# A change to a kernel

A Trainium2 kernel in raw Bass. Each change is traced through the code before it is run; then its result is given, and at the end why.

## The inputs

From the reference program:

~~~python
kernel_name = 'mk_decoder_preln_d2_seqx_r8_d2a8e2'
~~~

The reference program's inputs, by name, type and shape:

~~~text
x: float32 [16, 128, 128]
ctx_512: float32 [16, 120, 64]
L0_attn_W_in: float32 [128, 512]
L0_attn_W_delta: float32 [256, 256]
L0_attn_b_delta: float32 [256]
L0_attn_W_B: float32 [256, 16]
L0_attn_W_C: float32 [256, 16]
L0_attn_A_log: float32 [256, 16]
L0_attn_D_param: float32 [256]
L0_attn_W_out: float32 [256, 128]
L0_xattn_Wq: float32 [128, 128]
L0_xattn_bq: float32 [128]
L0_xattn_Wk: float32 [64, 128]
L0_xattn_bk: float32 [128]
L0_xattn_Wv: float32 [64, 128]
L0_xattn_bv: float32 [128]
L0_ffn_w_router: float32 [128, 8]
L0_ffn_w1: float32 [8, 128, 256]
L0_ffn_w3: float32 [8, 128, 256]
L0_ffn_w2: float32 [8, 256, 128]
L0_ffn_sw1: float32 [128, 256]
L0_ffn_sw3: float32 [128, 256]
L0_ffn_sw2: float32 [256, 128]
L1_attn_omega: float32 [1, 1, 256]
L1_attn_Win: float32 [512, 128]
L1_attn_Wl: float32 [256, 256]
L1_attn_bl: float32 [256]
L1_attn_Wv: float32 [256, 256]
L1_attn_bv: float32 [256]
L1_attn_Wout: float32 [128, 256]
L1_xattn_Wq: float32 [128, 128]
L1_xattn_bq: float32 [128]
L1_xattn_Wk: float32 [64, 128]
L1_xattn_bk: float32 [128]
L1_xattn_Wv: float32 [64, 128]
L1_xattn_bv: float32 [128]
L1_xattn_Wo: float32 [128, 128]
L1_xattn_bo: float32 [128]
L1_ffn_gate_wi: float32 [128, 512]
L1_ffn_gate_bi: float32 [512]
L1_ffn_gate_wo: float32 [512, 128]
L1_ffn_gate_bo: float32 [128]
L1_ffn_exp_wi: float32 [8, 128, 512]
L1_ffn_exp_bi: float32 [8, 512]
L1_ffn_exp_wo: float32 [8, 512, 128]
L1_ffn_exp_bo: float32 [8, 128]
~~~

## The kernel

This version passes the check below. Parts that the changes do not touch are left out, as marked.

~~~python
import numpy as np
import concourse.bass as bass
from concourse import mybir
from contextlib import ExitStack
F32 = mybir.dt.float32
BF16 = mybir.dt.bfloat16
F32R = mybir.dt.float32r
ALU = mybir.AluOpType
ACT = mybir.ActivationFunctionType
AX = mybir.AxisListType
P = 128
B, T, D = 16, 128, 128
N = B * T
GB = 4
NG = B // GB
GT = GB * T
DI = 256
HI = DI // P
NS = 16
LK, DC = 120, 64
E = 8
H0 = 256
M0 = H0 // P
H1 = 512
M1 = H1 // P
NH, DK = 16, 8
HQ = 4
EPS = 1e-5
SELU_L = 1.0507009873554805
SELU_A = 1.6732632423543772
SELU_LA = SELU_L * SELU_A
NLN = 6
EB = 8
UR = 8
def decoder_program(nc, a, out):
    with ExitStack() as ctx:
        def sb(name, shape, dt=F32):
            return ctx.enter_context(nc.sbuf_tensor(name, shape, dt))
        def sem(name):
            return ctx.enter_context(nc.semaphore(name))
        ps = ctx.enter_context(nc.psum_tensor("ps", [P, 8, GT], F32))
        X = sb("X", [P, B, D])
        LN = sb("LN", [P, 2, N])
# ... lines 44 to 51 left out
        ones = sb("ones", [P, P])
# ... lines 53 to 64 left out
        lm = sb("lm", [P, 2, 2, HI, B])
        grec = sb("grec", [P, 2, HI, B])
        rrec = sb("rrec", [P, HI, B])
        sdot = sb("sdot", [P, B])
        acc = sb("acc", [P, B])
# ... lines 70 to 84 left out
        with nc.sbuf_tensor("R", [P, 4, 2, 2 * GT], F32) as R:
# ... lines 86 to 89 left out
        with nc.sbuf_tensor("G", [P, 6, HI, N], F32) as G:
# ... lines 91 to 95 left out
        S = {}
# ... lines 97 to 113 left out
            def __init__(self, eng, s):
                self.eng, self.s, self.n = eng, s, 0
            def __call__(self, ins):
                self.n += 1
                ins.then_inc(self.s, 1)
                self.eng.wait_ge(self.s, self.n)
        block = ctx.enter_context(nc.Block())
        SPLIT = (0, 2, 3, 5)
        PARTS = ((0, 0), (0, 1), (1, 0))
# ... lines 123 to 127 left out
        GBUF = lambda i: G[:, i, :, :]
# ... lines 129 to 141 left out
        hidr = G[:, 4, :, :].rearrange("p h (s n) -> p (h s) n", n=2 * GT)
        pair = G[:, 5, 0, :].rearrange("p (k b e f) -> p k b e f", k=2, b=B, e=E)
        gl = G[:, 3, 0, :].rearrange("p (b d) -> p b d", b=B)
        top = G[:, 3, 1, 0:B * 8].rearrange("p (b k) -> p b k", b=B)
        cwT = G[0:E, 5, 1, :].rearrange("p (b t) -> p b t", b=B)
        xi, z1, lam, vv, nb, ww = (GBUF(i) for i in range(6))
        vb = LN[:]
        vw = R[:, 1:3, :, :].rearrange("p h s n -> p h (s n)")
        rvv = R[:, 3, :, :].rearrange("p s n -> p (s n)")
        col = lambda t, k: (t - k % 4) * (B // 4)
        sq = LN
        k1T = R[:, 1, :, :].rearrange("p s n -> p (s n)")[:, 0:B * LK].rearrange("p (b k) -> p b k", b=B)
        khl = R[:, 2:4, :, :].rearrange("p i s n -> p i (s n)")[:, :, 0:B * LK].rearrange("p i (b k) -> p i b k", b=B)
        v1S = G[:, 1, 0, :].rearrange("p (b d) -> p b d", b=B)
        p1 = G[:, 2, 0, 0:NH * LK].rearrange("p (h k) -> p h k", h=NH)
        e1 = G[:, 2, 1, 0:NH * LK].rearrange("p (h k) -> p h k", h=NH)
        n1 = G[:, 3, 0, 0:NH * LK].rearrange("p (h k) -> p h k", h=NH)
        n1T = G[:, 3, 1, :].rearrange("p (h q) -> p h q", h=NH)
        vz = G[:, 4, 0, 0:2 * HQ * P].rearrange("p (s j c) -> p s j c", s=2, j=HQ)
        oT = G[:, 4, 1, 0:P]
        bo_b = G[:, 4, 1, P:2 * P]
        def bank(i, n=1):
            return ps[:, i:i + n, :]
        @block.sync
        def _(sp):
# ... lines 167 to 171 left out
            def load(s, pairs):
                for name, src in pairs:
                    sp.dma_start(w[name][:], src).then_inc(S[s], 16)
            load("w_mamba", (("W_in", tiles(a["W_in"])), ("W_delta", half(a["W_delta"])), ("b_delta", a["b_delta"]),
                             ("W_BC", half(a["W_BC"])), ("A_log", half(a["A_log"])), ("D_param", a["D_param"]),
# ... lines 177 to 183 left out
            load("w_gate", (("gate_wi", tiles(a["gate_wi"])), ("gate_bi", a["gate_bi"]),
                            ("gate_wo", half(a["gate_wo"])), ("gate_bo", row(a["gate_bo"])),
                            ("exp_bi", a["exp_bi"]), ("exp_bo", a["exp_bo"])))
            def expert0(slot, s, w1, w3, w2):
                sp.dma_start(ew0[:, slot, 0, :], w1).then_inc(S[s], 16)
                sp.dma_start(ew0[:, slot, 1, :], w3).then_inc(S[s], 16)
                sp.dma_start(ew0[:, slot, 2, :].rearrange("p (m n) -> p m n", m=M0), half(w2)).then_inc(S[s], 16)
            expert0(0, "w_e0a", a["w1"][0], a["w3"][0], a["w2"][0])
            expert0(1, "w_e0b", a["w1"][1], a["w3"][1], a["w2"][1])
            for e in range(2, E + 1):
# ... lines 194 to 196 left out
                else:
                    expert0(0, "w_e0a", a["sw1"], a["sw3"], a["sw2"])
            def expert1(slot, s, e):
                sp.dma_start(ew1[:, slot, 0, :], a["exp_wi"][e]).then_inc(S[s], 16)
                sp.dma_start(ew1[:, slot, 1, :].rearrange("p (m n) -> p m n", m=M1), half(a["exp_wo"][e])).then_inc(S[s], 16)
# ... lines 202 to 211 left out
        def _(pool):
            step = Chain(pool, S["pool_step"])
            gp = nc.gpsimd
            def ln_scale(i, groups=range(NG)):
                for g in groups:
                    pool.wait_ge(S["ln_stats"], i * NG + g + 1)
                    step(gp.tensor_tensor(rstd[:, gb(g)], small[:, 0, gb(g)], mhalf[:, gb(g)], ALU.pow))
                    gp.tensor_tensor(shift[:, gb(g)], nmean[:, gb(g)], rstd[:, gb(g)], ALU.mult).then_inc(S["ln_scale"], 1)
            def split(n, src):
                step(gp.tensor_copy(whl[:, wslot(n), 0], src))
                gp.tensor_tensor(whl[:, wslot(n), 1], src, whl[:, wslot(n), 0].bitcast(F32), ALU.subtract).then_inc(S["w_split"], 1)
# ... lines 223 to 235 left out
            for r in range(P // 32):
# ... lines 237 to 239 left out
                step(gp.affine_select(out=part, in_=part, compare_op=ALU.is_ge, fill=0.0, base=DK - 1,
                                      pattern=[[DK, HQ]], channel_multiplier=-1))
            gp.memset(cw1[:], 0.0).then_inc(S["const_rest"], 1)
            for g in range(NG):
                pool.wait_ge(S["dl_done"], 2 * g + 2)
                for n in range(NS):
                    i, j = g * NS + n, n % 2
                    pool.wait_ge(S["b_copied"], i + 1)
                    if i >= 2:
                        pool.wait_ge(S["scanned"], i - 1)
                    gp.tensor_tensor(
                        dBu[:, j, :].rearrange("p (h n) -> p h n", h=HI), duT[:, :, gcols(g)],
                        Bsb[:, i % 4:i % 4 + 1, :].broadcast_to([P, HI, GT]), ALU.mult).then_inc(S["drive"], 1)
            step(gp.memset(nones[:], -1.0))
            ln_scale(1)
            def split_e0(e):
                pool.wait_ge(S["w_e0b" if e % 2 else "w_e0a"], 48 * (e // 2 + 1))
                if e >= 2:
                    pool.wait_ge(S["up_mm"], M0 * NG * (e - 1))
                split(N_E0 + e, ew0[:, e % 2, 0:2].rearrange("p w n -> p (w n)"))
            split_e0(0)
            split_e0(1)
            ln_scale(2)
            for e in range(2, E + 1):
                split_e0(e)
            pool.wait_ge(S["w_lru"], 16 * 6)
            pool.wait_ge(S["up_mm"], M0 * NG * E)
            split(N_WIN1, w["Win1"][:].rearrange("p m n -> p (m n)"))
            ln_scale(3)
            tok = lambda buf, g: buf[:, :, gcols(g)].rearrange("p h (b t) -> p h b t", b=GB)
            for g in range(NG):
                for buf, src, ready in ((vb, nb, "vv_read"), (vw, ww, "w_done")):
                    pool.wait_ge(S[ready], g + 1)
                    if buf is vb:
                        pool.wait_ge(S["nb_done"], g + 1)
                    gp.memset(tok(buf, g)[:, 0, :, 0:1], 0.0)
                    gp.tensor_tensor(tok(buf, g)[:, :, :, 1:T], tok(vv, g)[:, :, :, 1:T], tok(src, g)[:, :, :, 0:T - 1],
                                     ALU.mult).then_inc(S["dots_in"], 1)
                    pool.wait_ge(S["dots_in"], 2 * g + (1 if buf is vb else 2))
                    gp.tensor_tensor(tok(buf, g)[:, 0, :, 1:T], tok(buf, g)[:, 0, :, 1:T], tok(buf, g)[:, 1, :, 1:T], ALU.add)\
                        .then_inc(S["dots_sum"], 1)
            at = lambda buf, t: buf.rearrange("p h (b t) -> p h b t", b=B)[:, :, :, bass.ds(t, 1)].rearrange("p h b o -> p h (b o)")
            def add_drive(t, k):
                pool.wait_ge(S["r_lm"], t)
                gp.tensor_tensor(grec[:, k % 2], lm[:, (k - 1) % 2, 0], at(nb, t), ALU.subtract).then_inc(S["r_g"], 1)
            with pool.Fori(0, T - 2 * UR + 1, UR) as t0:
                for k in range(1, UR + 1):
                    add_drive(t0 + k, k)
            for t in range(T - UR + 1, T):
                add_drive(t, t % UR)
            ln_scale(4)
            pool.wait_ge(S["d_out"], NG)
            step(gp.memset(vz, 0.0))
            pool.wait_ge(S["hk_ev"], NG)
            gp.tensor_tensor(khl[:, 1].bitcast(F32R), k1T, khl[:, 0], ALU.subtract).then_inc(S["hk_split"], 1)
            def keys(b):
                if b >= 2:
                    pool.wait_ge(S["hs_mm"], 2 * (b - 1))
                for i in range(2):
                    ins = gp.tensor_tensor(kz[:, b % 2, i, :].rearrange("p (j k) -> p j k", j=HQ),
                                           khl[:, i, b, :].unsqueeze(1).broadcast_to([P, HQ, LK]),
                                           hmask[:].unsqueeze(2).broadcast_to([P, HQ, LK]), ALU.mult)
                ins.then_inc(S["kz_ready"], 1)
            pool.wait_ge(S["hk_split"], 1)
            keys(0)
            pool.wait_ge(S["bo_ev"], 1)
            pool.wait_ge(S["ln_xn"], 5 * NG)
            gp.tensor_tensor(X[:], X[:], bo_b.unsqueeze(1).broadcast_to([P, B, D]), ALU.add).then_inc(S["bo_add"], 1)
            for b in range(B):
                if b + 1 < B:
                    keys(b + 1)
                if b >= 2:
                    pool.wait_ge(S["ho_mm"], b - 1)
                for j in range(HQ):
                    ins = gp.tensor_copy(vz[0:LK, b % 2, j].rearrange("p (r i d) -> p r i d", r=4, i=HQ)[:, :, j, :],
                                         v1S[0:LK, b, :].rearrange("p (r i d) -> p r i d", r=4, i=HQ)[:, :, j, :])
                ins.then_inc(S["vz_ready"], 1)
                for q in range(2):
                    hh = slice(8 * q, 8 * q + 8)
                    pool.wait_ge(S["hs_inv"], 2 * b + q + 1)
                    if b:
                        pool.wait_ge(S["ht_mm"], 2 * b - 1 + q)
                    if q == 0 and b % GB == GB - 2 and b > GB:
                        ln_scale(5, (b // GB - 1,))
                    gp.tensor_tensor(n1[:, hh, :], e1[:, hh, :], small[:, 3, hh].unsqueeze(2).broadcast_to([P, 8, LK]), ALU.mult)\
                        .then_inc(S["hs_norm"], 1)
            pool.wait_ge(S["w_gate"], 16 * 6)
            split(N_GATE, w["gate_wi"][:].rearrange("p m n -> p (m n)"))
            def split_e1(e):
                pool.wait_ge(S["w_e1b" if e % 2 else "w_e1a"], 32 * (e // 2 + 1))
                if e >= 2:
                    pool.wait_ge(S["up1_mm"], M1 * NG * (e - 1))
                elif e == 1:
                    pool.wait_ge(S["gu_mm"], M1 * NG)
                split(N_E1 + e, ew1[:, e % 2, 0])
            ln_scale(5, (NG - 1,))
# ... lines 336 to 338 left out
        def _(act):
            sc = nc.scalar
            step = Chain(act, S["act_step"])
            def normalize(i, g):
                act.wait_ge(S["ln_scale"], i * NG + g + 1)
                for b in range(g * GB, (g + 1) * GB):
                    ins = sc.activation(xn[:, b, :], X[:, b, :], ACT.Identity, scale=rstd[:, b:b + 1], bias=shift[:, b:b + 1])
                ins.then_inc(S["ln_xn"], 1)
            def copy_xnT(i, g):
                act.wait_ge(S["ln_tr"], i * NG + g + 1)
                src = bank(ln_bank(i, g))[:, 0, :]
                if i == 2:
                    sc.copy(xnT[:, gcols(g)], src)
                sc.copy((xhl[:, 0] if i in SPLIT else xnT)[:, gcols(g)], src).then_inc(S["ln_xnT"], 1)
            def layer_norm(i):
                for g in range(NG + 1):
                    if g < NG:
                        normalize(i, g)
                    if g:
                        copy_xnT(i, g - 1)
# ... lines 359 to 384 left out
            for g in range(NG):
                act.wait_ge(S["dl_exp"], g + 1)
                sc.activation(tmpT[:, :, gcols(g)], tmpT[:, :, gcols(g)], ACT.Ln, bias=1.0).then_inc(S["dl_ln"], 1)
            def b_copy(i):
                act.wait_ge(S["b_bcast"], i + 1)
                if i >= 4:
                    act.wait_ge(S["drive"], i - 3)
                sc.copy(Bsb[:, i % 4, :], bank(4)[:, 0, :]).then_inc(S["b_copied"], 1)
            b_copy(0)
            b_copy(1)
            for g in range(NG):
                act.wait_ge(S["dl_done"], 2 * g + 1)
                for n in range(NS):
                    i, j = g * NS + n, n % 2
                    if i + 2 < NG * NS:
                        b_copy(i + 2)
                    if i >= 2:
                        act.wait_ge(S["scanned"], i - 1)
                    for m in range(HI):
                        sc.activation(
                            bank(2 * j + m)[:, 0, :].rearrange("p (b t) -> p b t", b=GB)[:, :, 1:T],
                            dT[:, m, gcols(g)].rearrange("p (b t) -> p b t", b=GB)[:, :, 1:T], ACT.Exp,
                            scale=negA[:, m, n:n + 1]).then_inc(S["decay"], 1)
            def keys_and_values(i, k_copy, v_copy):
                for g in range(NG):
                    normalize(i, g)
                    k_copy(g)
                    if g:
                        copy_xnT(i, g - 1)
                        v_copy(g - 1)
                copy_xnT(i, NG - 1)
                v_copy(NG - 1)
            def k0_copy(g):
                act.wait_ge(S["k_mm"], g + 1)
                sc.copy(kT[:, gb(g), :], bank(4 + g)[:, 0, 0:GB * LK].rearrange("p (b k) -> p b k", b=GB)).then_inc(S["k_ev"], 1)
            def v0_copy(g):
                act.wait_ge(S["v_mm"], g + 1)
                sc.copy(vS[0:LK, gb(g), :], bank(4 + g)[0:LK, 0, :].rearrange("p (b d) -> p b d", b=GB)).then_inc(S["v_ev"], 1)
# ... lines 423 to 435 left out
                for m in range(M0):
                    k = M0 * i + m
                    act.wait_ge(S["up_mm"], k + 1)
                    if i >= 2:
                        act.wait_ge(S["hid0"], k + 1 - 2 * M0)
                    sc.activation(sh[:, i % 2, m * GT:(m + 1) * GT], bank(m)[:, 0, :], ACT.Silu).then_inc(S["silu0"], 1)
                if i == 1:
                    act.wait_ge(S["rt_sub"], 1)
                    sc.activation(router[:, 1, :, :], router[:, 0, :, :], ACT.Exp).then_inc(S["rt_exp"], 1)
            layer_norm(3)
            act.wait_ge(S["coef_done"], 1)
            def xz_copy(g):
                for m in range(4):
                    act.wait_ge(S["xz_mm"], 4 * g + m + 1)
                    sc.copy((xi if m < HI else z1)[:, m % HI, gcols(g)], bank(4 + m)[:, 0, :]).then_inc(S["xz_ev"], 1)
            xz_copy(0)
            xz_copy(1)
            for g in range(NG):
                for m in range(HI):
                    act.wait_ge(S["l_mm"], HI * g + m + 1)
                    sc.activation(lam[:, m, gcols(g)], bank(m)[:, 0, :], ACT.Sigmoid, bias=w["bl"][:, m:m + 1])\
                        .then_inc(S["l_ev"], 1)
                for m in range(HI):
                    act.wait_ge(S["l_ev"], HI * g + m + 1)
                    sc.activation(lam[:, m, gcols(g)], lam[:, m, gcols(g)], ACT.Exp, scale=coef[:, 2, m:m + 1])\
                        .then_inc(S["lam_done"], 1)
# ... lines 462 to 467 left out
            def k1_copy(g):
                act.wait_ge(S["hk_mm"], g + 1)
                for dst in (k1T, khl[:, 0].bitcast(F32R)):
                    ins = sc.copy(dst[:, gb(g), :], bank(4 + g)[:, 0, 0:GB * LK].rearrange("p (b k) -> p b k", b=GB))
                ins.then_inc(S["hk_ev"], 1)
            def v1_copy(g):
                act.wait_ge(S["hv_mm"], g + 1)
                sc.copy(v1S[0:LK, gb(g), :], bank(4 + g)[0:LK, 0, :].rearrange("p (b d) -> p b d", b=GB)).then_inc(S["hv_ev"], 1)
# ... lines 476 to 482 left out
            def head_out_copy(b):
                act.wait_ge(S["ho_mm"], b + 1)
                if b:
                    act.wait_ge(S["hw_mm"], b)
                for r in range(4):
                    rows = slice(32 * r, 32 * r + 32)
                    ins = sc.copy(oT[rows, :], bank(6)[rows, 0, r * T:(r + 1) * T])
                ins.then_inc(S["ho_ev"], 1)
# ... lines 491 to 513 left out
            def selu(i, slot, banks, lin_bias, exp_bias, mm_s, act_s):
                for m in range(M1):
                    act.wait_ge(S[mm_s], M1 * i + m + 1)
                    sc.activation(G[:, 0, slot, m * GT:(m + 1) * GT], banks[:, m, :], ACT.Exp, bias=exp_bias[m])
                    sc.activation(G[:, 1, slot, m * GT:(m + 1) * GT], banks[:, m, :], ACT.Relu, bias=lin_bias[m],
                                  scale=SELU_L).then_inc(S[act_s], 1)
# ... lines 520 to 533 left out
        def _(dve):
            v = nc.vector
            step = Chain(dve, S["dve_step"])
            def ln_stats(i, g):
                bs = range(g * GB, (g + 1) * GB)
                for b in bs:
                    ins = v.bn_stats(stats[:, b, :], X[:, b, :])
                step(ins)
                for b in bs:
                    ins = v.bn_aggr(mv[:, b, :], stats[:, b, :])
                step(ins)
                v.tensor_scalar(nmean[:, gb(g)], mv[:, gb(g), 0], -1.0, None, ALU.mult)
                v.tensor_scalar(small[:, 0, gb(g)], mv[:, gb(g), 1], EPS, None, ALU.add).then_inc(S["ln_stats"], 1)
            def ln_lower(i, g):
                dve.wait_ge(S["ln_xnT"], i * NG + g + 1)
                v.tensor_tensor(xhl[:, 1, gcols(g)], bank(ln_bank(i, g))[:, 0, :], xhl[:, 0, gcols(g)].bitcast(F32),
                                ALU.subtract).then_inc(S["ln_lo"], 1)
            def layer_norm(i, complete):
                for g in range(NG + 2):
                    if g < NG:
                        complete(g)
                        ln_stats(i, g)
                    if g >= 2 and i in SPLIT:
                        ln_lower(i, g - 2)
# ... lines 558 to 572 left out
            def x_ready(g):
                dve.wait_ge(S[f"x_in{g}"], 16)
                if g == NG - 1:
                    dve.wait_ge(S["w_upper"], 1)
                    v.tensor_tensor(whl[:, wslot(0), 1], w["W_in"][:].rearrange("p m n -> p (m n)"),
                                    whl[:, wslot(0), 0].bitcast(F32), ALU.subtract).then_inc(S["w_split"], 1)
# ... lines 579 to 583 left out
            def bc_split(g):
                dve.wait_ge(S["bc_mm"], g + 1)
                psBC = bank(4 + g)[0:2 * NS, 0, :]
                rem = yT[0:2 * NS, 0, gcols(g)]
                mid = yT[0:2 * NS, 1, gcols(g)].bitcast(BF16)[:, 0:GT]
                step(v.tensor_copy(bc3[0:32, gcols(g)], psBC))
                step(v.tensor_tensor(rem, psBC, bc3[0:32, gcols(g)], ALU.subtract))
                step(v.tensor_copy(mid, rem))
                v.tensor_copy(bc3[32:64, gcols(g)], mid)
                v.tensor_tensor(bc3[64:96, gcols(g)], rem, mid, ALU.subtract).then_inc(S["bc_split"], 1)
            def relu_delta(g):
                for m in range(HI):
                    dve.wait_ge(S["dl_abs"], HI * g + m + 1)
                    v.tensor_scalar(dT[:, m, gcols(g)], bank(2 * (g % 2) + m)[:, 0, :], w["b_delta"][:, m:m + 1], 0.0,
                                    ALU.add, ALU.max).then_inc(S["dl_relu"], 1)
            def delta_and_drive(g):
                dve.wait_ge(S["dl_ln"], g + 1)
                dve.wait_ge(S["dl_relu"], HI * (g + 1))
                v.tensor_tensor(dT[:, :, gcols(g)], dT[:, :, gcols(g)], tmpT[:, :, gcols(g)], ALU.add).then_inc(S["dl_done"], 1)
                dve.wait_ge(S["dl_done"], 2 * g + 1)
                v.tensor_tensor(duT[:, :, gcols(g)], dT[:, :, gcols(g)], uT[:, :, gcols(g)], ALU.mult).then_inc(S["dl_done"], 1)
# ... lines 605 to 615 left out
            def scan(i):
                j = i % 2
                if i >= 2:
                    dve.wait_ge(S["hc"], i - 1)
                dve.wait_ge(S["decay"], HI * i + HI)
                dve.wait_ge(S["drive"], i + 1)
                v.tensor_tensor_scan(hst[:, j, :], bank(2 * j, 2).rearrange("p h n -> p (h n)"), dBu[:, j, :], 0.0,
                                     ALU.mult, ALU.add).then_inc(S["scanned"], 1)
            def gate_y(g):
                dve.wait_ge(S["y_acc"], (g + 1) * NS)
                v.tensor_tensor(yT[:, :, gcols(g)], bank(6, 2), zT[:, :, gcols(g)], ALU.mult).then_inc(S["y_gated"], 1)
# ... lines 627 to 643 left out
            def add_out(done, res):
                def complete(g):
                    dve.wait_ge(S[done], g + 1)
                    v.tensor_tensor(X[:, gb(g), :], X[:, gb(g), :], bank(g)[:, 0, :].rearrange("p (b d) -> p b d", b=GB),
                                    ALU.add).then_inc(S[res], 1)
                    dve.wait_ge(S[res], g + 1)
                return complete
# ... lines 651 to 662 left out
            def add_attended(g):
                dve.wait_ge(S["sc_exp"], GB * (g + 1))
                step(v.reciprocal(small[:, 3, gb(g)], small[:, 2, gb(g)]))
                dve.wait_ge(S["pv_mm"], g + 1)
                for b in range(GB):
                    bi = g * GB + b
                    v.scalar_tensor_tensor(X[:, bi, :], bank(g)[:, 0, b * D:(b + 1) * D], small[:, 3, bi:bi + 1], X[:, bi, :],
                                           ALU.mult, ALU.add).then_inc(S["pv_res"], 1)
                dve.wait_ge(S["pv_res"], GB * (g + 1))
            layer_norm(2, add_attended)
            def choose_experts():
                dve.wait_ge(S["rt_mm"], 1)
                lg = bank(7)[:, 0, 0:B * E].rearrange("p (b e) -> p b e", b=B)
                step(v.tensor_reduce(small[:, 1, :], lg, AX.X, ALU.max))
                v.tensor_tensor(router[:, 0], lg, small[:, 1, :].unsqueeze(2).broadcast_to([P, B, E]), ALU.subtract)\
                    .then_inc(S["rt_sub"], 1)
                dve.wait_ge(S["rt_exp"], 1)
                choose(router[:, 1], cw0[:, :, 0:E]).then_inc(S["rt_cw"], 1)
                dve.wait_ge(S["rt_cw"], 1)
            def add_expert(i, cw, e, dn, rs):
                g = i % NG
                dve.wait_ge(S[dn], i + 1)
                for b in range(GB):
                    bi = g * GB + b
                    ins = v.scalar_tensor_tensor(X[:, bi, :], bank(4 + i % 2)[:, 0, b * D:(b + 1) * D], cw[:, bi, e:e + 1],
                                                 X[:, bi, :], ALU.mult, ALU.add)
                ins.then_inc(S[rs], 1)
            for i in range((E + 1) * NG + 1):
                if i < (E + 1) * NG:
                    if i >= 2:
                        dve.wait_ge(S["down0"], i - 1)
                    for m in range(M0):
                        dve.wait_ge(S["silu0"], M0 * i + m + 1)
                        v.tensor_tensor(hidr[:, i % 2, m * GT:(m + 1) * GT], sh[:, i % 2, m * GT:(m + 1) * GT],
                                        bank(2 + m)[:, 0, :], ALU.mult).then_inc(S["hid0"], 1)
                    if i == 1:
                        choose_experts()
# ... lines 700 to 710 left out
            def shift_v(g):
                dve.wait_ge(S["dots_in"], 2 * (g + 1))
                v.tensor_tensor(tok(vv, g)[:, :, :, 0:T - 1], tok(vv, g)[:, :, :, 1:T], tok(lam, g)[:, :, :, 0:T - 1],
                                ALU.mult).then_inc(S["vl_done"], 1)
            for g in range(NG):
                for m in range(HI):
# ... lines 717 to 721 left out
                v.scalar_tensor_tensor(nb[:, :, gcols(g)], lam[:, :, gcols(g)], 1.0, xi[:, :, gcols(g)], ALU.subtract,
                                       ALU.mult).then_inc(S["nb_done"], 1)
                dve.wait_ge(S["vv_mm"], g + 1)
                v.reciprocal(rvv[:, gcols(g)], bank(3)[:, 0, :]).then_inc(S["vv_read"], 1)
                dve.wait_ge(S["vv_read"], g + 1)
                step(v.scalar_tensor_tensor(ww[:, :, gcols(g)], vv[:, :, gcols(g)], -2.0,
                                            rvv[:, gcols(g)].unsqueeze(1).broadcast_to([P, HI, GT]), ALU.mult, ALU.mult))
                v.tensor_tensor(ww[:, :, gcols(g)], ww[:, :, gcols(g)], lam[:, :, gcols(g)], ALU.mult).then_inc(S["w_done"], 1)
                if g:
                    shift_v(g - 1)
            shift_v(NG - 1)
            at = lambda buf, t: buf.rearrange("p h (b t) -> p h b t", b=B)[:, :, :, bass.ds(t, 1)].rearrange("p h b o -> p h (b o)")
            lamvl = G[:, 2:4, :, :]
            def to_next(t, k):
                src = lamvl.rearrange("p i h (b t) -> p i h b t", b=B)[:, :, :, :, bass.ds(t + 1, 1)]
                h = at(xi, t).unsqueeze(1).broadcast_to([P, 2, HI, B])
                return v.tensor_tensor(lm[:, k % 2], src.rearrange("p i h b o -> p i h (b o)"), h, ALU.mult)
            def advance(t, k, last=False):
                slot = lambda first: ps[:, first + k % 4, bass.ds(col(t, k), B)]
                dve.wait_ge(S["r_dot"], t)
                v.tensor_tensor(sdot[:], slot(0), acc[:], ALU.add).then_inc(S["r_s"], 1)
                dve.wait_ge(S["r_s"], t)
                v.tensor_tensor(rrec[:], at(ww, t), sdot[:].unsqueeze(1).broadcast_to([P, HI, B]), ALU.mult)\
                    .then_inc(S["r_r"], 1)
                dve.wait_ge(S["r_r"], t)
                dve.wait_ge(S["r_g"], t)
                v.tensor_tensor(at(xi, t), rrec[:], grec[:, k % 2], ALU.add).then_inc(S["r_h"], 1)
                if not last:
                    nxt = ps[:, 4 + (k + 1) % 4, bass.ds(col(t + 1, k + 1), B)]
                    v.tensor_tensor(acc[:], nxt, sdot[:], ALU.mult).then_inc(S["r_acc"], 1)
                    dve.wait_ge(S["r_h"], t)
                    to_next(t, k).then_inc(S["r_lm"], 1)
                    dve.wait_ge(S["r_acc"], t)
            dve.wait_ge(S["vl_done"], NG)
            step(v.memset(acc[:], 0.0))
            to_next(0, 0).then_inc(S["r_lm"], 1)
            with dve.Fori(0, T - 2 * UR + 1, UR) as t0:
                for k in range(1, UR + 1):
                    advance(t0 + k, k)
            for t in range(T - UR + 1, T):
                advance(t, t % UR, last=t == T - 1)
            dve.wait_ge(S["r_h"], T - 1)
            dve.wait_ge(S["z_silu"], HI)
            for g in range(NG):
                v.tensor_tensor(nb[:, :, gcols(g)], xi[:, :, gcols(g)], z1[:, :, gcols(g)], ALU.mult).then_inc(S["g1_ready"], 1)
            layer_norm(4, add_out("d_out", "d_res"))
            for g in range(NG):
                dve.wait_ge(S["hq_ev"], g + 1)
                v.scalar_tensor_tensor(qhl[:, 1, gcols(g)], bank(4 + g)[:, 0, :], w["bq1"][:, 0:1], qhl[:, 0, gcols(g)].bitcast(F32),
                                       ALU.add, ALU.subtract).then_inc(S["hq_lo"], 1)
            def head_sums(b, q):
                hh = slice(8 * q, 8 * q + 8)
                dve.wait_ge(S["hs_exp"], 2 * b + q + 1)
                step(v.tensor_reduce(small[:, 2, hh], e1[:, hh, :], AX.X, ALU.add))
                if b:
                    dve.wait_ge(S["hs_norm"], 2 * b - 1 + q)
                v.reciprocal(small[:, 3, hh], small[:, 2, hh]).then_inc(S["hs_inv"], 1)
            for b in range(B + 2):
# ... lines 780 to 796 left out
                if b >= 2:
                    c = b - 2
                    dve.wait_ge(S["hw_mm"], c + 1)
                    if c == 0:
                        dve.wait_ge(S["bo_add"], 1)
                    v.tensor_tensor(X[:, c, :], X[:, c, :], bank(7)[:, 0, 0:P], ALU.add).then_inc(S["hw_res"], 1)
                    if c % GB == GB - 1:
                        dve.wait_ge(S["hw_res"], c + 1)
# ... lines 805 to 808 left out
            v.tensor_scalar(ebs[:, 0, :], w["gate_bi"][:], SELU_L, None, ALU.mult)
            v.tensor_scalar(ebs[:, 1:, :], w["exp_bi"][:], SELU_L, None, ALU.mult).then_inc(S["coef_sp"], 1)
            def selu_sum(i, slot, a_s, h_s):
                for q in range(2):
                    half = slice(q * GT * M1 // 2, (q + 1) * GT * M1 // 2)
                    dve.wait_ge(S[a_s], M1 * i + (q + 1) * M1 // 2)
                    step(v.tensor_scalar(G[:, 0, slot, half], G[:, 0, slot, half], 1.0, 1.0, ALU.min, ALU.subtract))
                    ins = v.scalar_tensor_tensor(G[:, 2, slot, half], G[:, 0, slot, half], SELU_LA, G[:, 1, slot, half], ALU.mult,
                                                 ALU.add)
                ins.then_inc(S[h_s], 1)
# ... lines 819 to 865 left out
        def _(pe):
            mm = nc.tensor.matmul
            def transpose_xn(i, g):
                pe.wait_ge(S["ln_xn"], i * NG + g + 1)
                for b in range(GB):
                    ins = nc.tensor.transpose(bank(ln_bank(i, g))[:, 0, b * T:(b + 1) * T], xn[:, g * GB + b, :], ident[:])
                ins.then_inc(S["ln_tr"], 1)
            def down(i, ks, lhs, rhs, o, width=D):
                for b in range(GB):
                    for k in range(ks):
                        ins = mm(bank(o)[:, 0, b * width:(b + 1) * width], lhs(k, b), rhs(k), start=k == 0, stop=k == ks - 1)
                return ins
            def up(out, n, m, g):
                for k, (i, j) in enumerate(PARTS):
                    ins = mm(out, whl[:, wslot(n), i, m * P:(m + 1) * P], xhl[:, j, gcols(g)], start=k == 0, stop=k == 2)
                return ins
# ... lines 882 to 911 left out
            def broadcast(bank_i, r, g, s):
                mm(bank(bank_i)[:, 0, :], sel[:, r, :], bc3[:, gcols(g)],
                   start=True, stop=True).then_inc(S[s], 1)
            def b_row(i):
                if i:
                    pe.wait_ge(S["b_copied"], i)
                broadcast(4, i % NS, i // NS, "b_bcast")
            def c_row(i):
                if i:
                    pe.wait_ge(S["hc"], i)
                broadcast(5, i % NS + NS, i // NS, "c_bcast")
            def y_sum(i):
                pe.wait_ge(S["hc"], i + 1)
                for m in range(HI):
                    ins = mm(bank(6 + m)[:, 0, :], ident[:], hC[:, i % 2, m * GT:(m + 1) * GT], start=False,
                             stop=i % NS == NS - 1, skip_group_check=True)
                ins.then_inc(S["y_acc"], 1)
            for i in range(3):
                b_row(i)
            for i in range(NG * NS):
                g, n = divmod(i, NS)
                c_row(i)
                if i + 3 < NG * NS:
                    b_row(i + 3)
                if n == 1:
                    if g:
                        pe.wait_ge(S["y_gated"], g)
                    for m in range(HI):
                        mm(bank(6 + m)[:, 0, :], diagD[:, m, :], uT[:, m, gcols(g)], start=True, stop=False, skip_group_check=True)
                if i:
                    y_sum(i - 1)
            y_sum(NG * NS - 1)
            for g in range(NG):
                pe.wait_ge(S["y_gated"], NG)
# ... lines 946 to 948 left out
            for g in range(NG):
                mm(bank(4 + g)[:, 0, 0:GB * LK], w["Wk0"][:], w["ctxT"][:, gb(g), :].rearrange("p b k -> p (b k)"),
                   start=True, stop=True).then_inc(S["k_mm"], 1)
            for g in range(NG):
                transpose_xn(1, g)
# ... lines 954 to 957 left out
            for g in range(NG):
                pe.wait_ge(S["v_ev"], g + 1)
                pe.wait_ge(S["ln_xnT"], NG + g + 1)
                mm(bank(4 + g)[:, 0, :], w["Wq0"][:], xnT[:, gcols(g)], start=True, stop=True).then_inc(S["q_mm"], 1)
            for g in range(NG):
                pe.wait_ge(S["q_ev"], g + 1)
# ... lines 964 to 986 left out
            for i in range((E + 1) * NG + 1):
# ... lines 988 to 999 left out
                        up(bank(2 + m)[:, 0, :], N_E0 + e, M0 + m, g).then_inc(S["up_mm"], 1)
                if i >= 1:
                    c = i - 1
                    pe.wait_ge(S["hid0"], M0 * (c + 1))
                    if c >= 2:
                        pe.wait_ge(S["res0"], c - 1)
                    sl = (c // NG) % 2
                    down(c, M0, lambda k, b: hidr[:, c % 2, k * GT + b * T:k * GT + (b + 1) * T],
                         lambda k: ew0[:, sl, 2, k * D:(k + 1) * D], 4 + c % 2).then_inc(S["down0"], 1)
            for g in range(NG):
                transpose_xn(3, g)
            pe.wait_ge(S["w_lru"], 16 * 6)
            pe.wait_ge(S["w_split"], N_WIN1 + 1)
            def xz(g):
                pe.wait_ge(S["ln_lo"], 2 * NG + g + 1)
                if g == 0:
                    pe.wait_ge(S["res0"], (E + 1) * NG)
                for m in range(4):
                    if g:
                        pe.wait_ge(S["xz_ev"], 4 * g - 3 + m)
                    up(bank(4 + m)[:, 0, :], N_WIN1, m, g).then_inc(S["xz_mm"], 1)
            def lam_or_v(g, wt, banks, done, freed):
                for m in range(HI):
                    if freed[m][1] > 0:
                        pe.wait_ge(S[freed[m][0]], freed[m][1])
                    for k in range(HI):
                        ins = mm(bank(banks[m])[:, 0, :], wt[:, k, m * P:(m + 1) * P], xi[:, k, gcols(g)],
                                 start=k == 0, stop=k == HI - 1)
                    ins.then_inc(S[done], 1)
            def v_dot_v(g):
                pe.wait_ge(S["sq_done"], g + 1)
                if g:
                    pe.wait_ge(S["vv_read"], g)
                for k in range(HI):
                    ins = mm(bank(3)[:, 0, :], ones[:], sq[:, k, gcols(g)], start=k == 0, stop=k == HI - 1)
                ins.then_inc(S["vv_mm"], 1)
            xz(0)
            xz(1)
            for g in range(NG):
                pe.wait_ge(S["xz_ev"], 4 * g + HI)
                if g == 0:
                    pe.wait_ge(S["ln_lo"], 3 * NG)
                lam_or_v(g, w["Wl"], (0, 1), "l_mm", (("v2_ev", HI * g), ("l_ev", HI * g)))
                lam_or_v(g, w["Wv"], (2, 0), "v2_mm", (("v2_ev", HI * g - 1), ("l_ev", HI * g + 1)))
                if g + 2 < NG:
                    xz(g + 2)
                v_dot_v(g)
            for first, lhs, buf in ((0, nones, vb), (4, ones, vw)):
                pe.wait_ge(S["dots_sum"], 2 * NG - (buf is vb))
                for r in range(4):
                    rhs = buf[:, 0, :].rearrange("p (b c r) -> p r c b", b=B, r=4)[:, r]
                    ins = mm(bank(first + r)[:, 0, :].rearrange("p (c b) -> p c b", b=B), lhs[:], rhs, start=True, stop=True)
            ins.then_inc(S["r_dot"], 1)
            def dot(t, k):
                pe.wait_ge(S["r_lm"], t - 1)
                for h in range(HI):
                    ins = mm(ps[:, k % 4, bass.ds(col(t, k), B)], ones[:], lm[:, k % 2, 1, h, :], start=False, stop=h == HI - 1,
                             skip_group_check=True)
                ins.then_inc(S["r_dot"], 1)
            with pe.Fori(0, T - 2 * UR + 1, UR) as t0:
                for k in range(2, UR + 2):
                    dot(t0 + k, k)
            for t in range(T - UR + 2, T):
                dot(t, t % UR)
            for g in range(NG):
                pe.wait_ge(S["g1_ready"], g + 1)
                down(g, HI, lambda k, b: nb[:, k, (g * GB + b) * T:(g * GB + b + 1) * T], lambda k: w["Wout1"][:, k, :], g)\
                    .then_inc(S["d_out"], 1)
            pe.wait_ge(S["w_att"], 16 * 6)
            for g in range(NG):
                mm(bank(4 + g)[:, 0, 0:GB * LK], w["Wk1"][:], w["ctxT"][:, gb(g), :].rearrange("p b k -> p (b k)"),
                   start=True, stop=True).then_inc(S["hk_mm"], 1)
            for g in range(NG):
                transpose_xn(4, g)
# ... lines 1074 to 1077 left out
            for g in range(NG):
                pe.wait_ge(S["hv_ev"], g + 1)
                pe.wait_ge(S["ln_xnT"], 4 * NG + g + 1)
                mm(bank(4 + g)[:, 0, :], w["Wq1"][:], xnT[:, gcols(g)], start=True, stop=True).then_inc(S["hq_mm"], 1)
                if g == 0:
                    mm(bank(0)[:, 0, 0:P], ones[0:1, :], w["bo1"][:], start=True, stop=True).then_inc(S["bo_mm"], 1)
            pe.wait_ge(S["bo_ev"], 1)
            def head_scores(b, q):
                pe.wait_ge(S["kz_ready"], b + 1)
                for r in range(2 * q, 2 * q + 2):
                    rows = slice(32 * r, 32 * r + 32)
                    for n, (i, j) in enumerate(((0, 0), (0, 1), (1, 0))):
                        ins = mm(bank(r)[:, 0, 0:HQ * LK], qhl[rows, i, b * T:(b + 1) * T], kz[rows, b % 2, j, :],
                                 start=n == 0, stop=n == 2)
                ins.then_inc(S["hs_mm"], 1)
            def head_values(b):
                pe.wait_ge(S["ht_ev"], 2 * b + 2)
                pe.wait_ge(S["vz_ready"], b + 1)
                if b:
                    pe.wait_ge(S["ho_ev"], b)
                for j in range(HQ):
                    ins = mm(bank(6)[:, 0, :].rearrange("p (r q) -> p r q", r=4), vz[0:LK, b % 2, j, :],
                             n1T[0:LK].rearrange("p (r j) q -> p j r q", j=HQ)[:, j], start=j == 0, stop=j == HQ - 1)
                ins.then_inc(S["ho_mm"], 1)
            def head_out(b):
                pe.wait_ge(S["ho_ev"], b + 1)
                if b:
                    pe.wait_ge(S["hw_res"], b)
                mm(bank(7)[:, 0, 0:P], oT, w["Wo1"][:], start=True, stop=True).then_inc(S["hw_mm"], 1)
            pe.wait_ge(S["hq_lo"], 1)
            head_scores(0, 0)
# ... lines 1109 to 1128 left out
            def logits(g):
                pe.wait_ge(S["g_hid"], g + 1)
                for b in range(GB):
                    o = bank(4 + g)[:, 0, b * D:(b + 1) * D]
                    for m in range(M1):
                        mm(o, G[:, 2, g % 2, m * GT + b * T:m * GT + (b + 1) * T], w["gate_wo"][:, m, :], start=m == 0, stop=False)
                    ins = mm(o, ones[0:1, :], w["gate_bo"][:], start=False, stop=True)
                ins.then_inc(S["gl_mm"], 1)
# ... lines 1137 to 1184 left out
def kernel(**inputs):
# ... lines 1186 to 1189 left out
    I = {k: _np.asarray(v) for k, v in inputs.items()}
# ... lines 1191 to 1206 left out
    for name, src in (("Win1", "Win"), ("Wl", "Wl"), ("Wv", "Wv"), ("Wout1", "Wout")):
# ... lines 1208 to 1215 left out
    for name, v in lay.items():
        v = _np.ascontiguousarray(v)
        arrays[f"in_{name}_dram"] = v
        args[name] = nc.dram_tensor(f"in_{name}_dram", v.shape, _mybir.dt.from_np(v.dtype), kind="ExternalInput").ap()
    res = nc.dram_tensor("out_0_dram", (B, T, D), F32, kind="ExternalOutput").ap()
# ... lines 1221 to 1224 left out
~~~

## The check

Each version is built for the chip and then run in the instruction-level simulator with its race detector on. The run must end, and the outputs must be finite and agree with the reference within bounds. A version can fail by a data race, a semaphore race, a deadlock, NaN or inf, wrong values, a read of memory that it has not written, or a refusal by the build. The simulator fills memory that was never written with NaN and refuses most reads of bytes that still belong to an earlier tile.

## Change 1, to the kernel above

~~~diff
--- before.py
+++ after.py
@@ -31,7 +31,6 @@
 SELU_LA = SELU_L * SELU_A
 NLN = 6
 EB = 8
-UR = 8
 def decoder_program(nc, a, out):
     with ExitStack() as ctx:
         def sb(name, shape, dt=F32):
@@ -148,7 +147,8 @@
         vb = LN[:]
         vw = R[:, 1:3, :, :].rearrange("p h s n -> p h (s n)")
         rvv = R[:, 3, :, :].rearrange("p s n -> p (s n)")
-        col = lambda t, k: (t - k % 4) * (B // 4)
+        at = lambda buf, t: buf.rearrange("p h (b t) -> p h b t", b=B)[:, :, :, t]
+        slot = lambda first, t: ps[:, first + t % 4, t // 4 * B:(t // 4 + 1) * B]
         sq = LN
         k1T = R[:, 1, :, :].rearrange("p s n -> p (s n)")[:, 0:B * LK].rearrange("p (b k) -> p b k", b=B)
         khl = R[:, 2:4, :, :].rearrange("p i s n -> p i (s n)")[:, :, 0:B * LK].rearrange("p i (b k) -> p i b k", b=B)
@@ -268,7 +268,7 @@
             ln_scale(3)
             tok = lambda buf, g: buf[:, :, gcols(g)].rearrange("p h (b t) -> p h b t", b=GB)
             for g in range(NG):
-                for buf, src, ready in ((vb, nb, "vv_read"), (vw, ww, "w_done")):
+                for buf, src, ready in ((vb, nb, "vv_mm"), (vw, ww, "w_done")):
                     pool.wait_ge(S[ready], g + 1)
                     if buf is vb:
                         pool.wait_ge(S["nb_done"], g + 1)
@@ -278,15 +278,11 @@
                     pool.wait_ge(S["dots_in"], 2 * g + (1 if buf is vb else 2))
                     gp.tensor_tensor(tok(buf, g)[:, 0, :, 1:T], tok(buf, g)[:, 0, :, 1:T], tok(buf, g)[:, 1, :, 1:T], ALU.add)\
                         .then_inc(S["dots_sum"], 1)
-            at = lambda buf, t: buf.rearrange("p h (b t) -> p h b t", b=B)[:, :, :, bass.ds(t, 1)].rearrange("p h b o -> p h (b o)")
-            def add_drive(t, k):
+            def add_drive(t):
                 pool.wait_ge(S["r_lm"], t)
-                gp.tensor_tensor(grec[:, k % 2], lm[:, (k - 1) % 2, 0], at(nb, t), ALU.subtract).then_inc(S["r_g"], 1)
-            with pool.Fori(0, T - 2 * UR + 1, UR) as t0:
-                for k in range(1, UR + 1):
-                    add_drive(t0 + k, k)
-            for t in range(T - UR + 1, T):
-                add_drive(t, t % UR)
+                gp.tensor_tensor(grec[:, t % 2], lm[:, (t - 1) % 2, 0], at(nb, t), ALU.subtract).then_inc(S["r_g"], 1)
+            for t in range(1, T):
+                add_drive(t)
             ln_scale(4)
             pool.wait_ge(S["d_out"], NG)
             step(gp.memset(vz, 0.0))
@@ -396,8 +392,6 @@
                 act.wait_ge(S["dl_done"], 2 * g + 1)
                 for n in range(NS):
                     i, j = g * NS + n, n % 2
-                    if i + 2 < NG * NS:
-                        b_copy(i + 2)
                     if i >= 2:
                         act.wait_ge(S["scanned"], i - 1)
                     for m in range(HI):
@@ -405,6 +399,8 @@
                             bank(2 * j + m)[:, 0, :].rearrange("p (b t) -> p b t", b=GB)[:, :, 1:T],
                             dT[:, m, gcols(g)].rearrange("p (b t) -> p b t", b=GB)[:, :, 1:T], ACT.Exp,
                             scale=negA[:, m, n:n + 1]).then_inc(S["decay"], 1)
+                    if i + 2 < NG * NS:
+                        b_copy(i + 2)
             def keys_and_values(i, k_copy, v_copy):
                 for g in range(NG):
                     normalize(i, g)
@@ -442,13 +438,18 @@
                 if i == 1:
                     act.wait_ge(S["rt_sub"], 1)
                     sc.activation(router[:, 1, :, :], router[:, 0, :, :], ACT.Exp).then_inc(S["rt_exp"], 1)
-            layer_norm(3)
+            for g in range(NG):
+                normalize(3, g)
+                if g == NG - 2:
+                    for c in range(NG - 1):
+                        copy_xnT(3, c)
             act.wait_ge(S["coef_done"], 1)
             def xz_copy(g):
                 for m in range(4):
                     act.wait_ge(S["xz_mm"], 4 * g + m + 1)
                     sc.copy((xi if m < HI else z1)[:, m % HI, gcols(g)], bank(4 + m)[:, 0, :]).then_inc(S["xz_ev"], 1)
             xz_copy(0)
+            copy_xnT(3, NG - 1)
             xz_copy(1)
             for g in range(NG):
                 for m in range(HI):
@@ -730,36 +731,30 @@
                 if g:
                     shift_v(g - 1)
             shift_v(NG - 1)
-            at = lambda buf, t: buf.rearrange("p h (b t) -> p h b t", b=B)[:, :, :, bass.ds(t, 1)].rearrange("p h b o -> p h (b o)")
             lamvl = G[:, 2:4, :, :]
-            def to_next(t, k):
-                src = lamvl.rearrange("p i h (b t) -> p i h b t", b=B)[:, :, :, :, bass.ds(t + 1, 1)]
+            def to_next(t):
+                src = lamvl.rearrange("p i h (b t) -> p i h b t", b=B)[:, :, :, :, t + 1]
                 h = at(xi, t).unsqueeze(1).broadcast_to([P, 2, HI, B])
-                return v.tensor_tensor(lm[:, k % 2], src.rearrange("p i h b o -> p i h (b o)"), h, ALU.mult)
-            def advance(t, k, last=False):
-                slot = lambda first: ps[:, first + k % 4, bass.ds(col(t, k), B)]
+                return v.tensor_tensor(lm[:, t % 2], src, h, ALU.mult)
+            def advance(t, last=False):
                 dve.wait_ge(S["r_dot"], t)
-                v.tensor_tensor(sdot[:], slot(0), acc[:], ALU.add).then_inc(S["r_s"], 1)
+                v.tensor_tensor(sdot[:], slot(0, t), acc[:], ALU.add).then_inc(S["r_s"], 1)
                 dve.wait_ge(S["r_s"], t)
                 v.tensor_tensor(rrec[:], at(ww, t), sdot[:].unsqueeze(1).broadcast_to([P, HI, B]), ALU.mult)\
                     .then_inc(S["r_r"], 1)
                 dve.wait_ge(S["r_r"], t)
                 dve.wait_ge(S["r_g"], t)
-                v.tensor_tensor(at(xi, t), rrec[:], grec[:, k % 2], ALU.add).then_inc(S["r_h"], 1)
+                v.tensor_tensor(at(xi, t), rrec[:], grec[:, t % 2], ALU.add).then_inc(S["r_h"], 1)
                 if not last:
-                    nxt = ps[:, 4 + (k + 1) % 4, bass.ds(col(t + 1, k + 1), B)]
-                    v.tensor_tensor(acc[:], nxt, sdot[:], ALU.mult).then_inc(S["r_acc"], 1)
+                    v.tensor_tensor(acc[:], slot(4, t + 1), sdot[:], ALU.mult).then_inc(S["r_acc"], 1)
                     dve.wait_ge(S["r_h"], t)
-                    to_next(t, k).then_inc(S["r_lm"], 1)
+                    to_next(t).then_inc(S["r_lm"], 1)
                     dve.wait_ge(S["r_acc"], t)
             dve.wait_ge(S["vl_done"], NG)
             step(v.memset(acc[:], 0.0))
-            to_next(0, 0).then_inc(S["r_lm"], 1)
-            with dve.Fori(0, T - 2 * UR + 1, UR) as t0:
-                for k in range(1, UR + 1):
-                    advance(t0 + k, k)
-            for t in range(T - UR + 1, T):
-                advance(t, t % UR, last=t == T - 1)
+            to_next(0).then_inc(S["r_lm"], 1)
+            for t in range(1, T):
+                advance(t, last=t == T - 1)
             dve.wait_ge(S["r_h"], T - 1)
             dve.wait_ge(S["z_silu"], HI)
             for g in range(NG):
@@ -930,9 +925,9 @@
                 b_row(i)
             for i in range(NG * NS):
                 g, n = divmod(i, NS)
-                c_row(i)
                 if i + 3 < NG * NS:
                     b_row(i + 3)
+                c_row(i)
                 if n == 1:
                     if g:
                         pe.wait_ge(S["y_gated"], g)
@@ -1006,7 +1001,7 @@
                     sl = (c // NG) % 2
                     down(c, M0, lambda k, b: hidr[:, c % 2, k * GT + b * T:k * GT + (b + 1) * T],
                          lambda k: ew0[:, sl, 2, k * D:(k + 1) * D], 4 + c % 2).then_inc(S["down0"], 1)
-            for g in range(NG):
+            for g in range(NG - 1):
                 transpose_xn(3, g)
             pe.wait_ge(S["w_lru"], 16 * 6)
             pe.wait_ge(S["w_split"], N_WIN1 + 1)
@@ -1034,6 +1029,7 @@
                     ins = mm(bank(3)[:, 0, :], ones[:], sq[:, k, gcols(g)], start=k == 0, stop=k == HI - 1)
                 ins.then_inc(S["vv_mm"], 1)
             xz(0)
+            transpose_xn(3, NG - 1)
             xz(1)
             for g in range(NG):
                 pe.wait_ge(S["xz_ev"], 4 * g + HI)
@@ -1050,17 +1046,13 @@
                     rhs = buf[:, 0, :].rearrange("p (b c r) -> p r c b", b=B, r=4)[:, r]
                     ins = mm(bank(first + r)[:, 0, :].rearrange("p (c b) -> p c b", b=B), lhs[:], rhs, start=True, stop=True)
             ins.then_inc(S["r_dot"], 1)
-            def dot(t, k):
+            def dot(t):
                 pe.wait_ge(S["r_lm"], t - 1)
                 for h in range(HI):
-                    ins = mm(ps[:, k % 4, bass.ds(col(t, k), B)], ones[:], lm[:, k % 2, 1, h, :], start=False, stop=h == HI - 1,
-                             skip_group_check=True)
+                    ins = mm(slot(0, t), ones[:], lm[:, t % 2, 1, h, :], start=False, stop=h == HI - 1, skip_group_check=True)
                 ins.then_inc(S["r_dot"], 1)
-            with pe.Fori(0, T - 2 * UR + 1, UR) as t0:
-                for k in range(2, UR + 2):
-                    dot(t0 + k, k)
-            for t in range(T - UR + 2, T):
-                dot(t, t % UR)
+            for t in range(2, T):
+                dot(t)
             for g in range(NG):
                 pe.wait_ge(S["g1_ready"], g + 1)
                 down(g, HI, lambda k, b: nb[:, k, (g * GB + b) * T:(g * GB + b + 1) * T], lambda k: w["Wout1"][:, k, :], g)\
~~~

### Trace

1. Hunks in order.
- `UR` is deleted.
- `col` is replaced by shared `at` and `slot` with plain integer indices over `ps`.
- Pool's `vb` writes (buffer LN) now wait on `vv_mm` instead of `vv_read`.
- Pool's `add_drive` loop is unrolled (grec, lm, nb; `r_lm`, `r_g`).
- ACT's `b_copy(i + 2)` moves behind the decay activations (Bsb, bank 4, banks 0-3).
- ACT's `layer_norm(3)` is opened up, and `copy_xnT(3, 3)` comes after `xz_copy(0)`.
- DVE's recurrence is unrolled (lm, sdot, acc, rrec, xi, banks 0-7).
- PE's `b_row(i + 3)` goes before `c_row(i)` (banks 4, 5).
- PE's `transpose_xn(3, 3)` moves behind `xz(0)`.
- PE's `dot` is unrolled.

2. Are the addresses of the unrolled recurrence equal? The old column was `(t - k % 4) * (B // 4)`. `t0` is a multiple of 8, so k%4 = t%4. At t=1 the old value is 0 and the new `t // 4 * B` is 0. At t=66 it is 64*4 = 256, against 16*16 = 256. At t=127 it is 124*4 = 496, against 31*16 = 496, ending at 512, inside the bank. Banks are `first + t % 4` in both. `slot(4, t + 1)` is used only when `not last`, so t+1 reaches at most 127.

3. Coverage. Old Pool and DVE: t0 = 0..112 by 8 gives t = 1..120, and the tail gives 121..127. New: 1..127. Old PE: t = 2..121, then 122..127. New: 2..127. Parities k%2 and t%2 agree. `at` gives [P, HI, B], as the old `(b o)` merge did. In `to_next`, `src` is [P, 2, HI, B], equal to the broadcast `h` and `lm[:, t % 2]`. The printed engine blocks keep no use of `col` or `UR`; `slot` parameters elsewhere only shadow the new name.

4. Recurrence semaphores. `ins.then_inc(S["r_dot"], 1)` gives 1, and `to_next(0)` gives `r_lm` 1.
- t=1: sdot waits `r_dot` 1; `add_drive(1)` waits `r_lm` 1 and gives `r_g` 1.
- t=2: `dot(2)` waits `r_lm` 1 and reads lm slot 0, written by `to_next(0)`. `to_next(2)` rewrites slot 0 after DVE waited `r_dot` 2 and `r_g` 2. The latter covers `add_drive(1)`, which read slot 0.
- t=64: the same with slot 0 and bank 0. `dot(65)`, released by `r_lm` 64, writes bank 1, and DVE's next sum waits for it with `r_dot` 65.
- t=127: no `to_next`, so `r_lm` ends at 127, as Pool's last wait needs.

grec slot t%2 is rewritten by `add_drive(t)` after `r_lm` t, which follows advance(t-1); its reader of that slot was advance(t-2). Closed.

5. May Pool write `vb` before `vv_read`? `vb = LN[:]` and `sq = LN`, so the write overwrites what `v_dot_v` reads. `vv_mm` is attached to the last of the HI matmuls for bank 3. The Trainium skill's PSUM page says matmuls start and complete in program order and that an engine-attached increment fires on completion. So `vv_mm` >= g+1 means both reads of `sq[:, :, gcols(g)]` are over. At g=0 the write touches columns 0..511 only, at g=3 columns 1536..2047, while other groups' `sq` columns stay apart. The input nb is covered by `pool.wait_ge(S["nb_done"], g + 1)`. DVE's reciprocal reads bank 3 and writes `rvv` in R[:, 3], neither of which this Pool instruction touches. The vv and sq writers are left out, but PE waits `sq_done` before `vv_mm`, which carries the sq writer's completion. `shift_v` still waits `dots_in`. Closed.

6. Does ACT's later `b_copy` lose an order? Before, decays of i followed `b_bcast` i+3; now they do not. Decays write banks 0-3, guarded by `scanned` i-1; `b_bcast` speaks of bank 4. Bsb slot (i+2)%4 is still guarded by `drive` i-1, meaning drive(i-2) is done. At i=61, `b_copy(63)` is the last. Each of 64 copies occurs once.

7. Does PE's swap close a cycle with step 6? At i=0, `b_row(3)` waits `b_copied` 3, needing ACT iteration 0: `dl_done` 1 and no `scanned` wait. At i=20, `b_row(23)` waits `b_copied` 23, i.e. `b_copy(22)`, which needs `scanned` 19 and `drive` 19. Scan(18) needs `hc` 17, decay(18) and drive(18). `hc` 17 needs C rows up to 16, issued before. Drive(18) needs `b_copied` 19, from ACT iteration 16.

At i=16, `y_sum(15)` stands behind `b_row(19)`, which needs ACT's `dl_done` 3; it stood behind that row before too. The new requirement is scan(14), earlier than the `hc` 16 that `y_sum(15)` needs. `c_row(16)` now also waits for `dl_done` 3, which scan(16) requires through its decay anyway. From i=61 no `b_row` remains. The DVE order around `hc` is partly left out, but every added need is an earlier one. Banks 4 and 5 keep their own frees, `b_copied` and `hc`. Closed.

8. Does the reordered norm 3 run? ACT: normalize 0, 1, 2, copies 0, 1, 2, normalize 3. Copy 2 waits `ln_tr` 15; PE's `transpose_xn(3, 2)` waits `ln_xn` 15, given by normalize 2. DVE issues stats for group 2 before `ln_lower(3, 0)`, which waits `ln_xnT` 13. ACT reaches that copy after `ln_scale` 15, which those stats feed. DVE issues stats 3 before lower 1.

PE then does `xz(0)` on `ln_lo` 9, `res0` 36 and `w_split`; Pool issues that split before `ln_scale(3)`. `transpose_xn(3, 3)` waits `ln_xn` 16, given before ACT's `xz_copy(0)`. `xz_copy(0)` needs `xz_mm` 4, given before that transpose. ACT's copy 3 gets `ln_tr` 16. `xz(1)` waits `xz_ev` 1..4 (already given) and `ln_lo` 10. PE and ACT do not block each other.

9. Could `transpose_xn(3, 3)` overwrite an `xz(0)` result? `ln_bank` is left out. `xz(0)` fills banks 4-7 after only `ln_lo` 9, and the lam products in banks 0, 1, 2 wait for `ln_lo` 3*NG. That fits norm 3 using banks 0-3, clear of xz. `xhl` columns of group 3 are read first by `xz(3)`, after `ln_lo` 12, so its late write is ordered.

10. What does copy 3 newly depend on? `act.wait_ge(S["coef_done"], 1)` now precedes `copy_xnT(3, NG - 1)`, and DVE's `ln_lower(3, 3)` waits `ln_xnT` 16. If DVE gave `coef_done` only after its norm 3, this would be a cycle. The line that increments `coef_done` is left out, so its place cannot be read. No printed line puts it after the norm; the question remains the main open risk.

11. Weighing. The unrolling, the `vv_mm` wait and both B/C reorderings close on printed lines. The riskiest new access is Pool's `vb` write over `sq`, closed by `ins.then_inc(S["vv_mm"], 1)` on the last matmul. A hang through `coef_done` is possible only by an unseen placement. The forecast is a pass.

Verdict before the run: it passes the check (chance of passing: 80 in 100).

### Result

The version failed with a data race.

~~~text
PsumBankConflict: PSUM bank conflict (core 0): PE WRITE(ps) and the earlier DVE READ(ps) both use PSUM bank 3, partitions 0-31, and nothing orders them: the earlier instruction is DVE instruction #649 and engine PE is only synchronized with DVE instructions through #648.
Prior Instruction I-4255 : DVE Reciprocal wait:S[vv_mm]>=4 out=[dt.float32@R_set+7680:[[8192, 128], [1, 512]]] in=[dt.float32@ps_set+1536:[[4096, 128], [1, 512]]]  update:S[vv_read]++1
Current Instruction I-8650 :  PE Matmult out=[dt.float32@ps_set+1536:[[4096, 128], [1, 512]]] in=[dt.float32@LN_set+3:[[4096, 128], [4, 32], [128, 16]], dt.float32@diagD_set:[[256, 128], [1, 128]]] start_tensor_calc=True stop_tensor_calc=True tile_size=(128, 128) tile_position=(0, 0) 
~~~

## Trying a fix

The earlier instruction is DVE's reciprocal for g=3: it waits `vv_mm` 4, reads bank 3 (`ps` offset 1536 = 3*512), writes `rvv` at 6144 + 1536 = 7680 in R and gives `vv_read` 4. The current one is PE's preload with first=0, r=3, reading LN from offset 3 and overwriting bank 3. PE waits `dots_sum` 7, whose seventh increment is `vb` of group 3. Changing that Pool wait from `vv_read` to `vv_mm` left it needing only the matmuls and `nb_done` 4; the seven increments need `w_done` only up to 3. So DVE's last reciprocal is unordered. PE needs `vv_read` NG before the preload. Waiting there keeps Pool's earlier start. Banks 4-7 wait `dots_sum` 8, hence `w_done` 4, which follows `vv_read` 4.

~~~diff
--- before.py
+++ after.py
@@ -1041,4 +1041,5 @@
                     xz(g + 2)
                 v_dot_v(g)
+            pe.wait_ge(S["vv_read"], NG)
             for first, lhs, buf in ((0, nones, vb), (4, ones, vw)):
                 pe.wait_ge(S["dots_sum"], 2 * NG - (buf is vb))
~~~

The wait counts all four reciprocals, so no bank 3 read can overlap the preload. It cannot close a cycle: DVE's last reciprocal needs `vv_mm` 4, which PE gives in `v_dot_v(3)` before this wait. The count ends at NG, so it is reachable. The reported pair lies after norm 3 and the B/C stage, so those likely ran. The remaining risk is a hidden fault in the unrolled recurrence, whose slots, parities and counts agree with the old loop. Chance of passing: 91 in 100.

The patched version passed the check.

The pass confirms that `pe.wait_ge(S["vv_read"], NG)` was the missing order and that no further fault stops the check; the patched version was not run on a chip. It cures the fault and keeps every part of the change. Only r = 3 needs the wait, so it gives up a possible overlap of the products for r = 0 to 2 with the last reciprocal. By the printed waits, keeping Pool's `vv_read` wait for group 3 would close it too; that form was not run.

## Why change 1 failed

The rule is that an engine may rewrite a quadrant of a PSUM bank only after another engine's last read there is known to be done, and the writer has to learn of this itself or through a chain of waits. Before the change the chain ran through Pool: `vv_read`, then `dots_in` and `dots_sum`. PE's own `vv_read` wait in `v_dot_v` reaches only 3.

A chip is exposed too: the Trainium skill's PSUM page says a TensorE write and a VectorE read on one bank and quadrant at once raise `PSUM_COLLISION`, with wrong read data. Whether they overlap there depends on timing; not run.

The trace in hindsight. Step 5 went wrong. It checked the moved wait only for the memory that Pool's own instruction reads and writes, and set the reciprocal aside with the true remark that this instruction touches neither bank 3 nor `rvv`. It never asked who else relied on `vv_read` through Pool. PE's next write of bank 3 stands in print: `mm(bank(first + r)[:, 0, :]...` with first = 0, r = 3. Listing PE's waits on `vv_read` would have shown that the fourth read was left uncovered.

Step 4 checked the recurrence from `r_dot` 1 onward and never asked who frees banks 0 to 7 for the products that seed them. Step 11 repeated the error by calling the `vv_mm` wait closed.

Step 10's worry about `coef_done` did not come about: the patched version has the same reordering and passed with only one wait added.

To carry over. When a wait in one engine is moved to an earlier semaphore, follow the removed order through that engine's own increments to every engine that waits on them, and check each later write, of a PSUM bank or of SBUF, against the last read that the old semaphore vouched for.
